# A change to a kernel

A Trainium2 kernel in raw Bass. Each change is traced through the code before it is run; then its result is given, and at the end why.

## The inputs

The reference program's inputs, by name, type and shape:

~~~text
x: int32 [64, 128]
L0_tok_lora_down: float32 [8000, 16]
L0_tok_lora_up: float32 [16, 1024]
L0_attn_A_log: float32 [1024, 16]
L0_attn_D: float32 [1024]
L0_attn_x_proj_w: float32 [64, 1024]
L0_attn_dt_proj_w: float32 [1024, 32]
L0_attn_dt_proj_b: float32 [1024]
L0_ffn_weight: float32 [1024, 1024]
L0_ffn_bias: float32 [1024]
~~~

## The kernel

This version passes the check below. Parts that the changes do not touch are left out, as marked.

~~~python
import concourse.bass as bass
from concourse import mybir
from contextlib import ExitStack
FP32 = mybir.dt.float32
BF16 = mybir.dt.bfloat16
I32 = mybir.dt.int32
U32 = mybir.dt.uint32
ALU = mybir.AluOpType
ACT = mybir.ActivationFunctionType
AX = mybir.AxisListType
P = 128
BATCH, SEQ = 64, 128
VOCAB, RANK = 8000, 16
DIM = 1024
STATE = 16
DTR = 32
XP = DTR + 2 * STATE
KT = DIM // P
GB = 4
GROUPS = BATCH // GB
GT = GB * SEQ
# ... lines 22 to 24 left out
UNITS = STATE * 2
EPS = 1e-5
FP8_MAX = 448.0
EXP_BITS = 0x7F800000
MIN_NORMAL = 2.0 ** -6
ROUND = 1.5 * 2.0 ** 20
WEIGHT_PARTS = (0, 1, 2, 0, 1, 0)
W_X = 0
W_Z = W_X + DIM
W_H = W_Z + DIM
W_D = W_H + DIM
# ... lines 36 to 41 stand in the diff
PREP_AT = {
    0: {11: [("Z", 0)], 16: [("X", 0)], 17: [("U", 0)], 18: [("Z", 1)], 23: [("X", 1)], 24: [("U", 1)]},
# ... lines 44 to 49 stand in the diff
ACT_AFTER = 3
def slot_plan(h, final, prep):
    plan = []
    for u in range(UNITS):
# ... lines 54 to 59 stand in the diff
PLAN_FIRST = slot_plan(0, False, True)
PLAN = [slot_plan(0, True, True), slot_plan(1, True, True)]
# ... lines 62 to 78 stand in the diff
def setup_stage(nc, d, s):
    with ExitStack() as ctx:
        sb = lambda name, shape, dt: ctx.enter_context(nc.sbuf_tensor(name, shape, dt))
        pb = lambda name, shape, dt: ctx.enter_context(nc.psum_tensor(name, shape, dt))
        sem = lambda name: ctx.enter_context(nc.semaphore(name))
        ids = sb("ids", [P, BATCH], I32)
        idf = sb("idf", [P, 3, BATCH], FP32)
        araw = sb("araw", [P, KT, STATE], FP32)
        drow = sb("drow", [RANK, DIM], FP32)
        usum = sb("usum", [RANK, 2], FP32)
        xpw = sb("xpw", [P, KT, XP], FP32)
        dtw = sb("dtw", [DTR, DIM], FP32)
# ... lines 91 to 98 stand in the diff
        p_m = pb("p_mt", [P, 512], FP32)
        p_z = pb("p_z", [P, DIM], FP32)
# ... lines 101 to 107 stand in the diff
            sp.dma_start(w16[:, W_H:W_H + DIM], d["lora_up"]).then_inc(u_in, 16)
            sp.dma_start(xpw[:, :, :], d["xp_wT"].rearrange("(k p) n -> p k n", p=P)).then_inc(w_in, 16)
# ... lines 110 to 120 stand in the diff
        def _(pool):
            nc.gpsimd.memset(s["ident"][:, :], 0.0).then_inc(zero_ok, 1)
# ... lines 123 to 128 stand in the diff
            act.dma_start(araw[:, :, :], d["A_log"].rearrange("(k p) n -> p k n", p=P)).then_inc(a_in, 16)
            act.wait_ge(a_in, 16)
            nc.scalar.activation(s["aneg"][:, :, :], araw[:, :, :], ACT.Exp).then_inc(a_exp, 1)
        @block.tensor
        def _(pe):
            pe.wait_ge(ident_ok, 1)
            pe.wait_ge(uc_ok, 1)
            for k in range(KT):
                last = nc.tensor.transpose(p_ut[:, k * RANK:(k + 1) * RANK], w16[:, W_X + k * P:W_X + (k + 1) * P],
                                           s["ident"][0:RANK, 0:RANK])
            last.then_inc(uct_done, 1)
            pe.wait_ge(uct_ok, 1)
            pe.wait_ge(w_in, 32)
# ... lines 142 to 145 left out
            for k in range(KT):
                last = nc.tensor.matmul(p_m[0:DTR, 0:RANK], xpw[:, k, 0:DTR], uct[:, k, :], start=k == 0, stop=k == KT - 1)
            last.then_inc(m_done, 1)
            pe.wait_ge(m_ok, 1)
            for j in range(2):
                last = nc.tensor.matmul(p_z[0:RANK, j * 512:(j + 1) * 512], mdt[:, :], dtw[:, j * 512:(j + 1) * 512],
                                        start=True, stop=True)
            last.then_inc(z_done, 1)
        @block.vector
        def _(dve):
            chain = [0]
            def link(ins):
# ... lines 158 to 174 stand in the diff
            nc.vector.tensor_tensor(w16[:, W_D:W_D + DIM], w16[:, W_X:W_X + DIM], drow[:, :], ALU.mult)
            dve.wait_ge(m_done, 1)
            nc.vector.tensor_copy(mdt[:, :], p_m[0:DTR, 0:RANK]).then_inc(m_ok, 1)
# ... lines 178 to 196 stand in the diff
        et = sb("et", [STACK, 2, GT], BF16)
        eg = sb("eg", [P, GB, RANK], FP32)
        vsum = sb("vsum", [P, GB], FP32)
        var = sb("var", [P, 5, GB], FP32)
# ... lines 201 to 210 stand in the diff
        bnext = sb("bnext", [P, GB, STATE], FP32)
        bcur = sb("bcur", [P, GB, STATE], FP32)
        cbc = sb("cbc", [P, STATE, GT], FP32)
        zb = sb("zb", [P, 2, GT], FP32)
        ez = sb("ez", [P, 2, GT], FP32)
        ux = sb("ux", [P, 2, GT], FP32)
        dtt = sb("dtt", [P, 2, HT, GT], FP32)
        ut = sb("u_tok", [P, 2, GB, HD], FP32)
        v = sb("v", [P, 2, GB, HD], FP32)
        da = sb("da", [P, NDA, 2, GT], FP32)
        hs = sb("hs", [P, NH, 2 * GT], FP32)
        ps = sb("ps", [P, NP, 2, GT], FP32)
        h2t = sb("h2t", [P, HT, GT], FP32)
# ... lines 224 to 244 stand in the diff
            return slot_no(g, h, kind, arg), slot_side(g, h, kind, arg)
        def jobs(h, u, last):
            got = PREP_AT[h].get(u, [])
            return [] if last and h == 1 else got
        def z_no(g, h, q):
            return q if isinstance(g, int) and g < 0 else g * 4 + (2 + 2 * h + q)
        def unit_no(g, h, u):
            return g * (2 * UNITS) + (h * UNITS + u)
# ... lines 253 to 266 left out
        def _(sp):
            def c_job(g, ahead):
                no, _ = prep_slot(g, 1, "C", 0)
                sp.wait_ge(slot_read, no + 1)
                sp.dma_start(d["c"][bass.ds(ahead, 1), :, :].rearrange("o n t -> (o n) t"),
                             ct[:, :]).then_inc(c_stored, 16)
                sp.wait_ge(c_stored, ahead * 16 + 16)
                for c in range(4):
                    if not (isinstance(g, int) and g < 0):
                        sp.wait_ge(p_ready, unit_no(g, 1, 8 * c + 7) + 1)
                    sp.dma_start(cbc[:, 4 * c:4 * c + 4, :],
                                 d["c"][bass.ds(ahead, 1), 4 * c:4 * c + 4, :].rearrange("o n t -> o (n t)")
                                 .to_broadcast([P, 4 * GT])).then_inc(c_loaded[c], 16)
            def h2_job(g, h, gp, hp):
                for bp in range(2):
                    fno = (gp * 2 + hp) * 2 + bp
                    sp.wait_ge(h2o_ready, fno + 1)
                    sp.dma_start(h2v[:, bass.ds(gp * GB + 2 * bp, 2), hp * HD:(hp + 1) * HD],
                                 h2o[:, bp, :, :]).then_inc(h2_stored[bp], 16)
            def body(g, last):
                if not (isinstance(g, int) and g == 0):
                    h2_job(g, 0, g - 1, 1)
# ... lines 289 to 298 stand in the diff
                sp.wait_ge(h2_stored[bp], 16 * 2 * GROUPS)
        @block.gpsimd
        def _(pool):
            def ids_job(ahead):
                nc.gpsimd.tensor_copy(idcur[:, :], s["idx"][:, bass.ds(ahead * GB, GB)]).then_inc(pool_chain, 1)
            def gather_job():
                for b in range(GB):
                    nc.gpsimd.indirect_dma_start(
                        out=eraw[:, b, :], out_offset=None, in_=d["lora_down"],
                        in_offset=bass.IndirectOffsetOnAxis(ap=idcur[:, b:b + 1], axis=0)).then_inc(gathered, 16)
            def split(src, i, ahead, c):
# ... lines 310 to 313 left out
                nc.gpsimd.tensor_tensor(view[:, :, 0:3, :], times(src, 3), unit(3), ALU.mult).then_inc(pool_chain, 1)
                pool.wait_ge(pool_chain, at + 1)
                nc.gpsimd.tensor_tensor(erest[:, :, :], src, view[:, :, 0, :], ALU.subtract).then_inc(pool_chain, 1)
                pool.wait_ge(pool_chain, at + 2)
                nc.gpsimd.tensor_tensor(view[:, :, 3:5, :], times(erest[:, :, :], 2), unit(2), ALU.mult).then_inc(pool_chain, 1)
                pool.wait_ge(pool_chain, at + 3)
                nc.gpsimd.tensor_tensor(view[:, :, 5, :], erest[:, :, :], view[:, :, 3, :], ALU.subtract).then_inc(est_ready, 1)
                pool.wait_ge(est_ready, ahead * 2 + (i + 1))
            def split_job(ahead):
                pool.wait_ge(gathered, ahead * (16 * GB) + 16 * GB)
                split(eraw[:, :, :], 0, ahead, 1)
            def rstd_job(ahead):
                at = ahead * CHAIN + 4
                pool.wait_ge(var_ready, ahead + 1)
                nc.gpsimd.tensor_tensor(var[:, 1, :], var[:, 0, :], mhalf[:, :], ALU.pow).then_inc(pool_chain, 1)
                pool.wait_ge(pool_chain, at + 1)
                nc.gpsimd.tensor_tensor(var[:, 2, :], var[:, 1, :], var[:, 1, :], ALU.mult).then_inc(pool_chain, 1)
                pool.wait_ge(pool_chain, at + 2)
                nc.gpsimd.tensor_tensor(var[:, 3, :], var[:, 2, :], var[:, 0, :], ALU.mult).then_inc(pool_chain, 1)
                pool.wait_ge(pool_chain, at + 3)
                nc.gpsimd.tensor_tensor(var[:, 2, :], var[:, 3, :], mhalf[:, :], ALU.mult).then_inc(pool_chain, 1)
                pool.wait_ge(pool_chain, at + 4)
                nc.gpsimd.tensor_tensor(var[:, 3, :], var[:, 2, :], c15[:, :], ALU.add).then_inc(pool_chain, 1)
                pool.wait_ge(pool_chain, at + 5)
                nc.gpsimd.tensor_tensor(var[:, 4, :], var[:, 3, :], var[:, 1, :], ALU.mult).then_inc(pool_chain, 1)
                pool.wait_ge(pool_chain, at + 6)
                nc.gpsimd.tensor_tensor(esc[:, :, :], eraw[:, :, :], var[:, 4, :].unsqueeze(2).to_broadcast([P, GB, RANK]),
                                        ALU.mult).then_inc(pool_chain, 1)
                pool.wait_ge(pool_chain, at + 7)
                split(esc[:, :, :], 1, ahead, 11)
            def cmul(g, h, u):
# ... lines 345 to 348 left out
                pool.wait_ge(slot_read, sno + 1)
                b = back(g, h, u, NP)
                if b:
                    pool.wait_ge(r_done, unit_no(*b) + 1)
                nc.gpsimd.tensor_tensor(ps[:, u % NP, :, :], hs[:, u % NH, :].rearrange("p (j t) -> p j t", j=2),
                                        cbc[:, n:n + 1, :].to_broadcast([P, 2, GT]), ALU.mult).then_inc(p_ready, 1)
            def body(g, last):
                for h in range(2):
                    for u in range(UNITS):
                        if h == 1 and u == GATHER_AT and not last:
                            pool.wait_ge(pool_chain, g * CHAIN + (CHAIN + 1))
                        cmul(g, h, u)
                        if last and h == 1:
                            continue
                        if h == 1 and u == GATHER_AT - 1:
                            ids_job(g + 1)
                        if h == 1 and u == GATHER_AT:
                            gather_job()
                        if h == 1 and u == SPLIT_AT:
                            split_job(g + 1)
                        if h == 1 and u == RSTD_AT:
                            rstd_job(g + 1)
# ... lines 371 to 383 stand in the diff
            def softplus_job(g, h, q):
                z = z_no(g, h, q)
                act.wait_ge(z_ready, z + 1)
                nc.scalar.activation(ez[:, :, :], ez[:, :, :], ACT.Exp).then_inc(e_ready, 1)
                act.wait_ge(e_ready, z + 1)
                nc.scalar.activation(ez[:, :, :], ez[:, :, :], ACT.Ln, bias=1.0).then_inc(sp_ready, 1)
            def b_mul(g, h, n):
                b = back(g, h, 2 * n, 4)
                if b:
                    act.wait_ge(slot_full, slot_no(b[0], b[1], "S", b[2] + 1) + 1)
                for i in range(GB):
                    m = nc.scalar.activation(v[:, n % 2, i, :], ut[:, h, i, :], ACT.Copy, scale=bcur[:, i, n:n + 1])
                m.then_inc(v_ready, 1)
            def exp_a(g, h, u):
                n, q = u // 2, u % 2
                b = back(g, h, u, NDA)
                if b:
                    act.wait_ge(slot_read, slot_no(b[0], b[1], "S", b[2]) + 1)
# ... lines 402 to 407 left out
                m.then_inc(da_ready, 1)
            def body(g, last):
                for h in range(2):
                    if h == 0:
                        no = slot_no(g - 1, 1, "C", 0) if not isinstance(g, int) or g > 0 else PROLOGUE.index(("C", 0))
                        act.wait_ge(slot_read, no + 1)
                        if not static(g, 0):
                            act.wait_ge(v_ready, g * (2 * STATE))
                        nc.scalar.activation(bcur[:, :, :], bnext[:, :, :], ACT.Copy).then_inc(bcur_ready, 1)
                        act.wait_ge(bcur_ready, g + 1)
                    if h == 1:
                        no = slot_no(g, 0, "U", 1)
                    else:
                        no = slot_no(g - 1, 1, "U", 1) if not isinstance(g, int) or g > 0 else PROLOGUE.index(("U", 1))
                    act.wait_ge(slot_read, no + 1)
                    for u in range(UNITS):
# ... lines 424 to 429 stand in the diff
                            if u == Z_AT[h][q] + ACT_AFTER:
                                softplus_job(g, h, q)
            nc.scalar.preload_act_table_set("natural_log_exp_and_others")
# ... lines 433 to 439 stand in the diff
            def free_slot(no):
                if isinstance(no, int) and no < 2:
                    return
                pe.wait_ge(slot_read, no - 1)
            def trans(g, h, u):
                n, q = u // 2, u % 2
                no, side = slot_no(g, h, "S", u), slot_side(g, h, "S", u)
                free_slot(no)
                if q == 0:
                    pe.wait_ge(v_ready, g * (2 * STATE) + (h * STATE + n + 1))
# ... lines 450 to 453 left out
                m.then_inc(slot_full, 1)
            def reduce_n(g, h, u):
                n, q = u // 2, u % 2
                pe.wait_ge(p_ready, unit_no(g, h, u) + 1)
                for j in range(2):
                    m = nc.tensor.matmul(yp[:, 2 * q + j, :], ident[:, :], ps[:, u % NP, j, :],
                                         start=False, stop=n == STATE - 1)
                m.then_inc(r_done, 1)
            def residual(g, h, q):
                if not (isinstance(g, int) and g == 0 and h == 0):
                    pe.wait_ge(y_read, g * 4 + (2 * h + q - 1))
                for j in range(2):
# ... lines 466 to 471 stand in the diff
                for b in range(2):
                    for t in range(HT):
                        m = nc.tensor.transpose(slot[:, side, b * HD + t * P:b * HD + (t + 1) * P],
                                                h2t[:, t, (2 * bp + b) * P:(2 * bp + b + 1) * P], ident[:, :])
                m.then_inc(slot_full, 1)
            def prep(g, h, kind, arg, ahead):
                no, side = prep_slot(g, h, kind, arg)
                free_slot(no)
                if kind in "ER":
                    i = int(kind == "R")
                    pe.wait_ge(est_ready, ahead * 2 + (i + 1))
# ... lines 483 to 485 left out
                if kind == "G":
                    pe.wait_ge(slot_read, prep_slot(g, h, "E", 0)[0] + 1)
# ... lines 488 to 490 left out
                if kind == "C":
                    pe.wait_ge(slot_read, prep_slot(g, h, "R", 0)[0] + 1)
# ... lines 493 to 501 left out
                if kind == "U":
                    pe.wait_ge(slot_read, prep_slot(g, h, "X", arg)[0] + 1)
# ... lines 504 to 507 left out
                m.then_inc(slot_full, 1)
            def body(g, last):
                for h in range(2):
                    first = isinstance(g, int) and g == 0 and h == 0
                    for u in range(UNITS):
                        trans(g, h, u)
                        if u in (LAG, LAG + 1):
                            residual(g, h, u - LAG)
                        b = back(g, h, u, LAG)
                        if b:
                            reduce_n(*b)
# ... lines 519 to 531 stand in the diff
            for u in range(UNITS - LAG, UNITS):
                reduce_n(GROUPS - 1, 1, u)
            for bp in range(2):
                no, side = TAIL + bp, bp
# ... lines 536 to 541 stand in the diff
                dve.wait_ge(slot_full, no + 1)
                b = back(g, h, u, NH)
                if b:
                    dve.wait_ge(p_ready, unit_no(*b) + 1)
                nc.vector.tensor_tensor_scan(hs[:, u % NH, :], da[:, u % NDA, :, :].rearrange("p j t -> p (j t)"),
                                             slot[:, side, :], 0.0, ALU.mult, ALU.add).then_inc(slot_read, 1)
            def y_out(g, h, q):
                dve.wait_ge(r_done, unit_no(g, h, UNITS - 2 + q) + 1)
                nc.vector.tensor_copy(h2t[:, 2 * q:2 * q + 2, :], yp[:, 2 * q:2 * q + 2, :]).then_inc(y_read, 1)
            def h2_out(no, side, bp, g, h):
                dve.wait_ge(slot_full, no + 1)
# ... lines 553 to 559 left out
                m.then_inc(slot_read, 1)
            def h2_stats(no, bp, g, h):
                tile = g * GB + 2 * bp
                dve.wait_ge(slot_read, no + 1)
                for b in range(2):
                    nc.vector.bn_stats(s["stats"][:, bass.ds(tile + b, 1), h, :].rearrange("p o f -> p (o f)"), h2o[:, bp, b, :])
                nc.vector.tensor_reduce(s["hmin"][:, bass.ds(tile, 2), h], h2o[:, bp, :, :], AX.X, ALU.min).then_inc(h2o_ready, 1)
            def prep(g, h, kind, arg, ahead):
                no, side = prep_slot(g, h, kind, arg)
                dve.wait_ge(slot_full, no + 1)
                if kind in "ER":
                    m = nc.vector.tensor_copy(et[:, int(kind == "R"), :], slot[:, side, :].bitcast(BF16)[0:STACK, 0:GT])
                if kind == "G":
                    nc.vector.tensor_tensor(eg[:, :, :], slot[:, side, 0:GB * RANK].rearrange("p (b n) -> p b n", b=GB),
                                            eraw[:, :, :], ALU.mult).then_inc(slot_read, 1)
                    dve.wait_ge(slot_read, no + 1)
                    nc.vector.reduce_sum(vsum[:, :], eg[:, :, :], axis=AX.X).then_inc(eg_ok, 1)
                    dve.wait_ge(eg_ok, ahead + 1)
                    nc.vector.tensor_scalar(var[:, 0, :], vsum[:, :], 0.0, EPS, ALU.max, ALU.add).then_inc(var_ready, 1)
# ... lines 579 to 585 left out
                if kind == "Z":
# ... lines 587 to 593 left out
                    m.then_inc(slot_read, 1)
                    dve.wait_ge(slot_read, no + 1)
                    nc.vector.tensor_scalar(ez[:, :, :], zb[:, :, :], 30.0, None, ALU.min).then_inc(z_ready, 1)
# ... lines 597 to 608 left out
                m.then_inc(slot_read, 1)
            def body(g, last):
                for h in range(2):
                    first = isinstance(g, int) and g == 0 and h == 0
                    gp, hp = (g - 1, 1) if h == 0 else (g, 0)
                    for u in range(UNITS):
                        scan(g, h, u)
                        if not first and u in (LAG - 2, LAG - 1):
                            y_out(gp, hp, u - (LAG - 2))
                        if u in F_AT and not first:
                            bp = F_AT[u]
                            h2_out(slot_no(g, h, "F", bp), slot_side(g, h, "F", bp), bp, gp, hp)
# ... lines 621 to 659 stand in the diff
            for bp in range(2):
                h2_out(TAIL + bp, bp, bp, GROUPS - 1, 1)
                h2_stats(TAIL + bp, bp, GROUPS - 1, 1)
def ffn_stage(nc, d, s):
    with ExitStack() as ctx:
        sb = lambda name, shape, dt: ctx.enter_context(nc.sbuf_tensor(name, shape, dt))
        pb = lambda name, shape, dt: ctx.enter_context(nc.psum_tensor(name, shape, dt))
        sem = lambda name: ctx.enter_context(nc.semaphore(name))
# ... lines 668 to 678 left out
        cm = sb("cm", [P, 4], FP32)
        row = sb("row2", [1, P], FP32)
        ones = sb("ones2", [1, P], FP32)
        identb = sb("identb", [P, P], BF16)
        wq = s["wq"]
        brow = sb("brow", [1, 2, DIM], FP32)
        bpart = sb("bpart", [1, 3, DIM], BF16)
        bst = sb("bst", [3, DIM], BF16)
        ones3 = sb("ones3", [3, P], BF16)
# ... lines 688 to 700 left out
        (identb_ok, bias_in, var_ok, std_ok, cm_ok, row_done, max_ok, bc_done, ones_ok, scale_ok, dve_chain, _,
         v_ready, hb_ready, q_ready, qp_ready, qt_ready, acc_ready, o_ready) = (sem("f_" + n) for n in names)
        h2_in = [sem(f"f_h2_in{j}") for j in range(UN)]
        o_out = [sem(f"f_o_out{j}") for j in range(OP)]
        e_done = sem("f_e_done")
        m_ready, w_ready, bpart_ok, bst_in, ones3_ok = (sem("f_" + n) for n in ("m_ready", "w_ready", "bpart_ok", "bst_in", "ones3_ok"))
# ... lines 707 to 714 left out
        def _(sp):
            sp.dma_start(brow[:, 0, :], d["ffn_b"]).then_inc(bias_in, 16)
            sp.wait_ge(bpart_ok, 1)
            for i in range(3):
                sp.dma_start(bst[i:i + 1, :], bpart[:, i, :]).then_inc(bst_in, 16)
            def body(i):
                for j in range(UN):
                    sp.wait_ge(o_ready, i * UN + (j + 1))
                    sp.dma_start(ov[:, bass.ds(i * UN + j, 1), :].rearrange("p o c -> p (o c)"), o[:, j % OP, :]).then_inc(o_out[j % OP], 16)
            turns(nc.sync, body)
            for j in range(OP):
                sp.wait_ge(o_out[j], 16 * (BATCH // OP))
        @block.gpsimd
        def _(pool):
            def body(i):
                for j in range(UN):
# ... lines 731 to 733 left out
                    nc.gpsimd.tensor_tensor(w[:, j % 2, :], v[:, j % 2, :], m[:, j % 2, :], ALU.add).then_inc(w_ready, 1)
            turns(nc.gpsimd, body)
        @block.scalar
        def _(act):
            def load(i, j):
                act.dma_start(h2[:, j, :], h2v[:, bass.ds(i * UN + j, 1), :].rearrange("p o c -> p (o c)")).then_inc(h2_in[j], 16)
# ... lines 740 to 774 left out
        def _(pe):
            pe.wait_ge(cm_ok, 1)
            nc.tensor.transpose(p_m[0:1, 0:P], cm[:, 0:1], s["ident"][:, :]).then_inc(row_done, 1)
            pe.wait_ge(ones_ok, 1)
            pe.wait_ge(max_ok, 1)
            nc.tensor.matmul(p_m[:, P:P + 1], ones[0:1, :], row[0:1, 0:1], start=True, stop=True).then_inc(bc_done, 1)
# ... lines 781 to 788 left out
            def products(i, j):
# ... lines 790 to 792 left out
                for n in range(2):
# ... lines 794 to 796 left out
                    if static(i, 0) and j == 0 and n == 0:
                        pe.wait_ge(bst_in, 48)
                        pe.wait_ge(ones3_ok, 1)
# ... lines 800 to 810 left out
        def _(dve):
            chain = [0]
            def link(ins):
                chain[0] += 1
                ins.then_inc(dve_chain, 1)
                dve.wait_ge(dve_chain, chain[0])
            part = s["stats"][:, :, :, :].rearrange("p b h (a c) -> p b (h a) c", c=3)
# ... lines 818 to 824 left out
            nc.vector.tensor_scalar(ms[:, 1, :], ms[:, 0, :], 1.0 / DIM, EPS, ALU.mult, ALU.add).then_inc(var_ok, 1)
# ... lines 826 to 830 left out
            link(nc.vector.tensor_tensor(ext[:, 1, :], mean[:, :], ext[:, 1, :], ALU.subtract))
            link(nc.vector.tensor_tensor(ext[:, 0, :], ext[:, 0, :], ext[:, 1, :], ALU.max))
            link(nc.vector.tensor_tensor(ext[:, 0, :], ext[:, 0, :], rstd[:, :], ALU.mult))
            nc.vector.reduce_max(cm[:, 0:1], ext[:, 0, :], axis=AX.X).then_inc(cm_ok, 1)
            nc.vector.memset(ones[:, :], 1.0).then_inc(ones_ok, 1)
            nc.vector.tensor_copy(identb[:, :], s["ident"][:, :]).then_inc(identb_ok, 1)
            dve.wait_ge(row_done, 1)
            nc.vector.reduce_max(row[0:1, 0:1], p_m[0:1, 0:P], axis=AX.X).then_inc(max_ok, 1)
            dve.wait_ge(bc_done, 1)
            link(nc.vector.tensor_scalar(cm[:, 1:2], p_m[:, P:P + 1], 1e-12, 1.0 / FP8_MAX, ALU.max, ALU.mult))
            link(nc.vector.reciprocal(cm[:, 2:3], cm[:, 1:2]))
# ... lines 842 to 855 stand in the diff
                    dve.wait_ge(m_ready, i * UN + j)
                nc.vector.tensor_scalar(e[:, :].bitcast(I32), v[:, j % 2, :].bitcast(I32), EXP_BITS, None,
                                        ALU.bitwise_and).then_inc(e_done, 1)
            def constant(i, j):
                dve.wait_ge(e_done, i * UN + (j + 1))
                nc.vector.tensor_scalar(m[:, j % 2, :], e[:, :], MIN_NORMAL, ROUND, ALU.max, ALU.mult).then_inc(m_ready, 1)
            def rounded(i, j):
                dve.wait_ge(w_ready, i * UN + (j + 1))
                if not (static(i, 0) and j < 2):
                    dve.wait_ge(qp_ready, i * UN + (j - 1))
                nc.vector.tensor_tensor(q[:, j % 2, :], w[:, j % 2, :], m[:, j % 2, :], ALU.subtract).then_inc(q_ready, 1)
            def output(i, j):
                dve.wait_ge(acc_ready, i * UN + (j + 1))
                if not (static(i, 0) and j < OP):
                    dve.wait_ge(o_out[j % OP], i * (16 * UN // OP) + 16 * (j // OP))
                nc.vector.scalar_tensor_tensor(o[:, j % OP, :], acc[:, j % 2, :], cm[:, 3:4], h2[:, j, :],
                                               ALU.mult, ALU.add).then_inc(o_ready, 1)
            def body(i):
                for j in range(UN):
                    exponent(i, j)
                    if not (static(i, 0) and j < 1):
# ... lines 877 to 882 stand in the diff
            turns(nc.vector, body)
            rounded(TURNS - 1, UN - 1)
            output(TURNS - 1, UN - 3)
            output(TURNS - 1, UN - 2)
            output(TURNS - 1, UN - 1)
def build(nc, d):
    d["h2"] = nc.dram_tensor("h2_scratch", (BATCH * SEQ, DIM), FP32, kind="Internal").ap()
    d["c"] = nc.dram_tensor("c_scratch", (GROUPS, STATE, GT), FP32, kind="Internal").ap()
    with ExitStack() as ctx:
        s = {}
        for name, shape, dt in (
                ("ident", [P, P], FP32),
                ("winv", [P, 1], FP32),
# ... lines 896 to 907 stand in the diff
def kernel(x, L0_tok_lora_down, L0_tok_lora_up, L0_attn_A_log, L0_attn_D, L0_attn_x_proj_w, L0_attn_dt_proj_w,
           L0_attn_dt_proj_b, L0_ffn_weight, L0_ffn_bias):
    import numpy as np
    import concourse.bacc as bacc
    from concourse.bass_utils import run_bass_kernel_spmd
    arrays = {
        "x": np.ascontiguousarray(np.asarray(x).T),
        "lora_down": np.ascontiguousarray(L0_tok_lora_down),
# ... lines 916 to 934 left out
~~~

## The check

Each version is built for the chip and then run in the instruction-level simulator with its race detector on. The run must end, and the outputs must be finite and agree with the reference within bounds. A version can fail by a data race, a semaphore race, a deadlock, NaN or inf, wrong values, a read of memory that it has not written, or a refusal by the build. The simulator fills memory that was never written with NaN and refuses most reads of bytes that still belong to an earlier tile.

## Change 1, to the kernel above

~~~diff
--- before.py
+++ after.py
@@ -36,6 +36,7 @@
 W_G = W_D + DIM
 W_BC = W_G + RANK
 W_COLS = W_BC + 2 * STATE
+FOLD = 8
 LAG = 3
 NDA, NH, NP = 4, 4, 4
 F_AT = {6: 0, 9: 1}
@@ -44,6 +45,11 @@
     1: {7: [("E", 0)], 8: [("G", 0)], 12: [("R", 0)], 13: [("C", 0)], 14: [("Z", 0)], 18: [("X", 0)],
         19: [("U", 0)], 20: [("Z", 1)], 24: [("X", 1)], 25: [("U", 1)]},
 }
+W_MAX_AT = {3 * k + 1: k for k in range(KT)}
+W_BC_AT = {27: 0, 29: 1}
+W_ROUND_AT = {
+    0: {4: 0, 13: 1, 21: 2, 27: 3}, 1: {3: 4, 11: 5, 18: 6, 25: 7}}
+W_LATE = 3
 PROLOGUE = [("E", 0), ("G", 0), ("R", 0), ("C", 0), ("Z", 0), ("X", 0), ("U", 0), ("Z", 1), ("X", 1), ("U", 1)]
 GATHER_AT, SPLIT_AT, RSTD_AT = 2, 5, 9
 Z_AT = {h: {q: u for u, jobs in PREP_AT[h].items() for kind, q in jobs if kind == "Z"} for h in (0, 1)}
@@ -54,6 +60,8 @@
         plan.append(("S", u))
         if final and u in F_AT:
             plan.append(("F", F_AT[u]))
+        if not final and u in W_BC_AT:
+            plan.append(("M", W_BC_AT[u]))
         if prep:
             plan += PREP_AT[h].get(u, [])
     return plan
@@ -62,17 +70,17 @@
 PLAN_LAST = slot_plan(1, True, False)
 N0 = len(PROLOGUE)
 NG = len(PLAN[0]) + len(PLAN[1])
-assert N0 % 2 == 0 and NG % 2 == 0 and UNITS % NP == 0 and UNITS % NH == 0 and UNITS % NDA == 0
+assert len(PLAN_FIRST) == len(PLAN[0]) and N0 % 2 == 0 and NG % 2 == 0 and UNITS % NP == 0 and UNITS % NH == 0 and UNITS % NDA == 0
 def static(g, value):
     return isinstance(g, int) and g == value
 def slot_at(g, h, kind, arg):
     if static(g, 0) and h == 0:
-        return 2 + PLAN_FIRST.index((kind, arg))
+        return PLAN_FIRST.index((kind, arg))
     if static(g, GROUPS - 1) and h == 1:
         return len(PLAN[0]) + PLAN_LAST.index((kind, arg))
     return (len(PLAN[0]) if h else 0) + PLAN[h].index((kind, arg))
 def slot_no(g, h, kind, arg):
-    return g * NG + (N0 - 2 + slot_at(g, h, kind, arg))
+    return g * NG + (N0 + slot_at(g, h, kind, arg))
 def slot_side(g, h, kind, arg):
     return slot_at(g, h, kind, arg) % 2
 TAIL = slot_no(GROUPS - 1, 1, "S", UNITS - 1) + 1
@@ -91,8 +99,8 @@
         uct = sb("uct", [P, KT, RANK], FP32)
         mdt = sb("mdt", [DTR, RANK], FP32)
         w16 = sb("w16", [RANK, W_COLS], FP32)
-        rest = sb("rest", [RANK, W_COLS], FP32)
-        part = sb("part", [RANK, 3, W_COLS], BF16)
+        wide = sb("wide", [RANK * FOLD, W_COLS // FOLD], FP32)
+        part = sb("part", [RANK * FOLD, 3, W_COLS // FOLD], BF16)
         p_ut = pb("p_ut", [P, 512], FP32)
         p_g = pb("p_g", [P, 512], FP32)
         p_bc = pb("p_bc", [P, 512], FP32)
@@ -101,7 +109,7 @@
         ids_in, u_in, a_in, w_in, d_in = (sem(n) for n in ("ids_in", "u_in", "a_in", "w_in", "d_in"))
         ident_ok, zero_ok, uc_ok, uct_done, uct_ok = (sem(n) for n in ("ident_ok", "zero_ok", "uc_ok", "uct_done", "uct_ok"))
         m_done, m_ok, z_done, part_ok, stacked = (sem(n) for n in ("m_done", "m_ok", "z_done", "part_ok", "stacked"))
-        a_exp, dve_chain = sem("a_exp"), sem("dve_chain")
+        a_exp, dve_chain, idx_ok, w16_ok, wide_in = (sem(n) for n in ("a_exp", "dve_chain", "idx_ok", "w16_ok", "wide_in"))
         block = ctx.enter_context(nc.Block())
         @block.sync
         def _(sp):
@@ -110,11 +118,14 @@
             sp.dma_start(dtw[:, :], d["dt_wT"]).then_inc(w_in, 16)
             sp.dma_start(drow[:, :], d["D"].to_broadcast([RANK, DIM])).then_inc(d_in, 16)
             sp.dma_start(s["dtb"][:, :], d["dt_b"]).then_inc(d_in, 16)
+            sp.wait_ge(w16_ok, 1)
+            sp.dma_start(wide[:, :], w16[:, :].rearrange("r (f c) -> r f c", f=FOLD)).then_inc(wide_in, 16)
             for i in range(3):
                 sp.wait_ge(part_ok, i + 1)
                 for c, which in enumerate(WEIGHT_PARTS):
                     if which == i:
-                        sp.dma_start(s["wst"][c * RANK:(c + 1) * RANK, :], part[:, i, :]).then_inc(stacked, 16)
+                        sp.dma_start(s["wst"][c * RANK:(c + 1) * RANK, :].rearrange("r (f c) -> r f c", f=FOLD),
+                                     part[:, i, :]).then_inc(stacked, 16)
             sp.wait_ge(stacked, 16 * len(WEIGHT_PARTS))
             sp.wait_ge(d_in, 32)
         @block.gpsimd
@@ -123,6 +134,13 @@
             pool.wait_ge(zero_ok, 1)
             nc.gpsimd.affine_select(out=s["ident"][:, :], in_=s["ident"][:, :], compare_op=ALU.not_equal, fill=1.0,
                                     base=0, pattern=[[-1, P]], channel_multiplier=1).then_inc(ident_ok, 1)
+            pool.wait_ge(idx_ok, 1)
+            nc.gpsimd.tensor_copy(s["idcur"][:, :], s["idx"][:, 0:GB]).then_inc(s["pool_chain"], 1)
+            pool.wait_ge(s["pool_chain"], 1)
+            for b in range(GB):
+                nc.gpsimd.indirect_dma_start(
+                    out=s["eraw"][:, b, :], out_offset=None, in_=d["lora_down"],
+                    in_offset=bass.IndirectOffsetOnAxis(ap=s["idcur"][:, b:b + 1], axis=0)).then_inc(s["gathered"], 16)
         @block.scalar
         def _(act):
             act.dma_start(ids[:, :], d["x"]).then_inc(ids_in, 16)
@@ -158,17 +176,17 @@
                 chain[0] += 1
                 ins.then_inc(dve_chain, 1)
                 dve.wait_ge(dve_chain, chain[0])
+            dve.wait_ge(ids_in, 16)
+            link(nc.vector.tensor_copy(idf[:, 0, :], ids[:, :]))
+            link(nc.vector.tensor_scalar(idf[:, 1, :], idf[:, 0, :], 0.0, float(VOCAB), ALU.is_lt, ALU.mult))
+            link(nc.vector.tensor_tensor(idf[:, 2, :], idf[:, 0, :], idf[:, 1, :], ALU.add))
+            nc.vector.tensor_scalar(s["idx"][:, :], idf[:, 2, :], 0.0, float(VOCAB - 1), ALU.max, ALU.min).then_inc(idx_ok, 1)
             dve.wait_ge(u_in, 16)
             link(nc.vector.reduce_sum(usum[:, 0:1], w16[:, W_H:W_H + DIM], axis=AX.X))
             link(nc.vector.tensor_scalar(usum[:, 1:2], usum[:, 0:1], -1.0 / DIM, None, ALU.mult))
             nc.vector.tensor_scalar(w16[:, W_X:W_X + DIM], w16[:, W_H:W_H + DIM], usum[:, 1:2], None, ALU.add).then_inc(uc_ok, 1)
             dve.wait_ge(uct_done, 1)
             nc.vector.tensor_copy(uct[:, :, :], p_ut[:, 0:KT * RANK].rearrange("p (k n) -> p k n", k=KT)).then_inc(uct_ok, 1)
-            dve.wait_ge(ids_in, 16)
-            link(nc.vector.tensor_copy(idf[:, 0, :], ids[:, :]))
-            link(nc.vector.tensor_scalar(idf[:, 1, :], idf[:, 0, :], 0.0, float(VOCAB), ALU.is_lt, ALU.mult))
-            link(nc.vector.tensor_tensor(idf[:, 2, :], idf[:, 0, :], idf[:, 1, :], ALU.add))
-            nc.vector.tensor_scalar(s["idx"][:, :], idf[:, 2, :], 0.0, float(VOCAB - 1), ALU.max, ALU.min)
             dve.wait_ge(a_exp, 1)
             nc.vector.tensor_scalar(s["aneg"][:, :, :], s["aneg"][:, :, :], -1.0, None, ALU.mult)
             dve.wait_ge(d_in, 32)
@@ -178,19 +196,19 @@
             nc.vector.tensor_scalar(w16[:, W_G:W_G + RANK], p_g[0:RANK, 0:RANK], 1.0 / DIM, None, ALU.mult)
             nc.vector.tensor_copy(w16[:, W_BC:W_COLS], p_bc[0:RANK, 0:2 * STATE])
             dve.wait_ge(z_done, 1)
-            link(nc.vector.tensor_copy(w16[:, W_Z:W_Z + DIM], p_z[0:RANK, :]))
-            nc.vector.tensor_copy(part[:, 0, :], w16[:, :]).then_inc(part_ok, 1)
+            nc.vector.tensor_copy(w16[:, W_Z:W_Z + DIM], p_z[0:RANK, :]).then_inc(w16_ok, 1)
+            dve.wait_ge(wide_in, 16)
+            nc.vector.tensor_copy(part[:, 0, :], wide[:, :]).then_inc(part_ok, 1)
             dve.wait_ge(part_ok, 1)
-            link(nc.vector.tensor_tensor(rest[:, :], w16[:, :], part[:, 0, :], ALU.subtract))
-            nc.vector.tensor_copy(part[:, 1, :], rest[:, :]).then_inc(part_ok, 1)
+            link(nc.vector.tensor_tensor(wide[:, :], wide[:, :], part[:, 0, :], ALU.subtract))
+            nc.vector.tensor_copy(part[:, 1, :], wide[:, :]).then_inc(part_ok, 1)
             dve.wait_ge(part_ok, 2)
-            nc.vector.tensor_tensor(part[:, 2, :], rest[:, :], part[:, 1, :], ALU.subtract).then_inc(part_ok, 1)
+            nc.vector.tensor_tensor(part[:, 2, :], wide[:, :], part[:, 1, :], ALU.subtract).then_inc(part_ok, 1)
 def scan_stage(nc, d, s):
     with ExitStack() as ctx:
         sb = lambda name, shape, dt: ctx.enter_context(nc.sbuf_tensor(name, shape, dt))
         pb = lambda name, shape, dt: ctx.enter_context(nc.psum_tensor(name, shape, dt))
         sem = lambda name: ctx.enter_context(nc.semaphore(name))
-        eraw = sb("eraw", [P, GB, RANK], FP32)
         esc = sb("esc", [P, GB, RANK], FP32)
         erest = sb("erest", [P, GB, RANK], FP32)
         est = sb("est", [P, 2, GB, STACK], BF16)
@@ -201,10 +219,10 @@
         mhalf = sb("mhalf", [P, GB], FP32)
         c15 = sb("c15", [P, GB], FP32)
         one = sb("one", [P, 1], FP32)
-        idcur = sb("idcur", [P, GB], U32)
         ct = sb("ct", [STATE, GT], FP32)
         identb = sb("identb1", [P, P], BF16)
-        wabs = sb("wabs", [P, 8], FP32)
+        wabs = sb("wabs", [P, KT + 2], FP32)
+        wk = sb("wk", [P, DIM], FP32)
         wexp = sb("wexp", [P, DIM], FP32)
         wrow = sb("wrow", [1, P], FP32)
         ones = sb("ones1", [1, P], FP32)
@@ -224,21 +242,20 @@
         h2o = sb("h2o", [P, 2, 2, HD], FP32)
         slot = pb("slot", [P, 2, 2 * GT], FP32)
         yp = pb("yp", [P, HT, GT], FP32)
-        names = ("da_ready v_ready slot_full slot_read p_ready r_done y_read est_ready gathered z_ready e_ready "
+        names = ("da_ready v_ready slot_full slot_read p_ready r_done y_read est_ready z_ready e_ready "
                  "sp_ready dt_ready var_ready bcur_ready h2_stored c_stored h2o_ready zero_ok").split()
-        (da_ready, v_ready, slot_full, slot_read, p_ready, r_done, y_read, est_ready, gathered, z_ready, e_ready,
+        (da_ready, v_ready, slot_full, slot_read, p_ready, r_done, y_read, est_ready, z_ready, e_ready,
          sp_ready, dt_ready, var_ready, bcur_ready, h2_stored0, c_stored, h2o_ready, zero_ok) = (sem(n) for n in names)
-        pool_chain, dve_chain, eg_ok, mhalf_ok, w_in, wmax_col, wmax_row, wmax_one, wmax_bc, ones_ok, wq_ok = (
-            sem(n) for n in ("pool_chain", "dve_chain1", "eg_ok", "mhalf_ok", "w_in1", "wmax_col", "wmax_row",
-                             "wmax_one", "wmax_bc", "ones_ok1", "wq_ok"))
+        dve_chain, eg_ok, mhalf_ok, w_in, wabs_done, wmax_col, wq_ok = (
+            sem(n) for n in ("dve_chain1", "eg_ok", "mhalf_ok", "w_in1", "wabs_done", "wmax_col", "wq_ok"))
+        pool_chain, gathered, eraw, idcur = (s[n] for n in ("pool_chain", "gathered", "eraw", "idcur"))
         h2_stored = [h2_stored0, sem("h2_stored1")]
         c_loaded = [sem(f"c_loaded{c}") for c in range(4)]
         block = ctx.enter_context(nc.Block())
         h2v = d["h2"].rearrange("(b p) c -> p b c", p=P)
+        wkv = d["ffn_wT"].rearrange("(k p) n -> k p n", p=P)
         ident, wst = s["ident"], s["wst"]
         CHAIN = 14
-        wraw = [ring[:, :, :, :].rearrange("p a b c -> p (a b c)").rearrange("p (k n) -> p k n", n=DIM)
-                for ring in (v, ps)]
         def prep_slot(g, h, kind, arg):
             if isinstance(g, int) and g < 0:
                 return PROLOGUE.index((kind, arg)), PROLOGUE.index((kind, arg)) % 2
@@ -289,10 +306,11 @@
                 h2_job(g, 1, g, 0)
                 if not last:
                     c_job(g, g + 1)
-            wv = d["ffn_wT"].rearrange("(a k p) n -> a p k n", p=P, a=2)
-            for i in range(2):
-                sp.dma_start(wraw[i], wv[i]).then_inc(w_in, 16)
             c_job(-1, 0)
+            for k in range(KT):
+                if k:
+                    sp.wait_ge(wabs_done, k)
+                sp.dma_start(wk[:, :], wkv[k]).then_inc(w_in, 16)
             groups(nc.sync, body)
             h2_job(GROUPS, 0, GROUPS - 1, 1)
             for bp in range(2):
@@ -371,13 +389,9 @@
             nc.gpsimd.memset(mhalf[:, :], -0.5)
             nc.gpsimd.memset(one[:, :], 1.0)
             nc.gpsimd.memset(c15[:, :], 1.5).then_inc(mhalf_ok, 1)
-            ids_job(0)
-            pool.wait_ge(pool_chain, 1)
-            gather_job()
             pool.wait_ge(mhalf_ok, 1)
             split_job(0)
             rstd_job(0)
-            pool.wait_ge(wq_ok, KT)
             groups(nc.gpsimd, body)
         @block.scalar
         def _(act):
@@ -424,6 +438,10 @@
                         if u % 2 == 0:
                             b_mul(g, h, u // 2)
                         exp_a(g, h, u)
+                        if last and u in W_ROUND_AT[h]:
+                            k = W_ROUND_AT[h][u]
+                            act.wait_ge(*((wq_ok, k) if k else (wabs_done, KT)))
+                            act.dma_start(wk[:, :], wkv[k]).then_inc(w_in, 16)
                         if last and h == 1:
                             continue
                         for q in range(2):
@@ -433,7 +451,6 @@
             for q in range(2):
                 softplus_job(-1, 1, q)
             act.wait_ge(zero_ok, 1)
-            act.wait_ge(wq_ok, KT)
             groups(nc.scalar, body)
         @block.tensor
         def _(pe):
@@ -466,6 +483,15 @@
                     c = (h * HT + 2 * q + j) * P
                     nc.tensor.matmul(yp[:, 2 * q + j, :], wst[:, W_H + c:W_H + c + P], et[:, 0, :], start=True, stop=False)
                     nc.tensor.matmul(yp[:, 2 * q + j, :], wst[:, W_D + c:W_D + c + P], et[:, 1, :], start=False, stop=False)
+            def max_turn(i):
+                no, side = slot_no(0, 0, "M", i), slot_side(0, 0, "M", i)
+                free_slot(no)
+                if i == 0:
+                    pe.wait_ge(wmax_col, 1)
+                    nc.tensor.transpose(slot[0:1, side, 0:P], wabs[:, KT:KT + 1], ident[:, :]).then_inc(slot_full, 1)
+                else:
+                    pe.wait_ge(slot_read, slot_no(0, 0, "M", 0) + 1)
+                    nc.tensor.matmul(slot[:, side, 0:1], ones[0:1, :], wrow[0:1, 0:1], start=True, stop=True).then_inc(slot_full, 1)
             def h2_trans(no, side, bp, yno):
                 free_slot(no)
                 pe.wait_ge(y_read, yno)
@@ -519,13 +545,10 @@
                         if u in F_AT and not first:
                             bp = F_AT[u]
                             h2_trans(slot_no(g, h, "F", bp), slot_side(g, h, "F", bp), bp, g * 4 + 2 * h)
+                        if first and u in W_BC_AT:
+                            max_turn(W_BC_AT[u])
                         for kind, arg in jobs(h, u, last):
                             prep(g, h, kind, arg, g + 1)
-            pe.wait_ge(ones_ok, 1)
-            pe.wait_ge(wmax_col, 1)
-            nc.tensor.transpose(yp[0:1, 0, 0:P], wabs[:, 2:3], ident[:, :]).then_inc(wmax_row, 1)
-            pe.wait_ge(wmax_one, 1)
-            nc.tensor.matmul(yp[:, 1, 0:1], ones[0:1, :], wrow[0:1, 0:1], start=True, stop=True).then_inc(wmax_bc, 1)
             for kind, arg in PROLOGUE:
                 prep(-1, 1, kind, arg, 0)
             groups(nc.tensor, body)
@@ -536,6 +559,34 @@
                 h2_trans(no, side, bp, 4 * GROUPS)
         @block.vector
         def _(dve):
+            chain = [0]
+            def link(ins):
+                chain[0] += 1
+                ins.then_inc(dve_chain, 1)
+                dve.wait_ge(dve_chain, chain[0])
+            def weight_max(k):
+                dve.wait_ge(w_in, 16 * (k + 1))
+                nc.vector.tensor_reduce(wabs[:, k:k + 1], wk[:, :], AX.X, ALU.max, apply_absolute_value=True).then_inc(wabs_done, 1)
+                if k == KT - 1:
+                    dve.wait_ge(wabs_done, KT)
+                    nc.vector.reduce_max(wabs[:, KT:KT + 1], wabs[:, 0:KT], axis=AX.X).then_inc(wmax_col, 1)
+            def max_out(i):
+                no, side = slot_no(0, 0, "M", i), slot_side(0, 0, "M", i)
+                dve.wait_ge(slot_full, no + 1)
+                if i == 0:
+                    nc.vector.reduce_max(wrow[0:1, 0:1], slot[0:1, side, 0:P], axis=AX.X).then_inc(slot_read, 1)
+                else:
+                    nc.vector.tensor_scalar(s["winv"][:, :], slot[:, side, 0:1], 1e-12, 1.0 / FP8_MAX, ALU.max,
+                                            ALU.mult).then_inc(slot_read, 1)
+                    dve.wait_ge(slot_read, no + 1)
+                    nc.vector.reciprocal(wabs[:, KT + 1:KT + 2], s["winv"][:, :])
+            def round_weight(k):
+                dve.wait_ge(w_in, 16 * (KT + k + 1))
+                link(nc.vector.tensor_scalar(wk[:, :], wk[:, :], wabs[:, KT + 1:KT + 2], None, ALU.mult))
+                link(nc.vector.tensor_scalar(wexp[:, :].bitcast(I32), wk[:, :].bitcast(I32), EXP_BITS, None, ALU.bitwise_and))
+                link(nc.vector.tensor_scalar(wexp[:, :], wexp[:, :], MIN_NORMAL, ROUND, ALU.max, ALU.mult))
+                link(nc.vector.tensor_tensor(wk[:, :], wk[:, :], wexp[:, :], ALU.add))
+                nc.vector.tensor_tensor(s["wq"][:, k, :], wk[:, :], wexp[:, :], ALU.subtract).then_inc(wq_ok, 1)
             def scan(g, h, u):
                 no, side = slot_no(g, h, "S", u), slot_side(g, h, "S", u)
                 dve.wait_ge(da_ready, unit_no(g, h, u) + 1)
@@ -621,39 +672,21 @@
                         if u - 1 in F_AT and not first:
                             bp = F_AT[u - 1]
                             h2_stats(slot_no(g, h, "F", bp), bp, gp, hp)
+                        if first and u in W_MAX_AT:
+                            weight_max(W_MAX_AT[u])
+                        if first and u in W_BC_AT:
+                            max_out(W_BC_AT[u])
+                        if last and u - W_LATE in W_ROUND_AT[h]:
+                            round_weight(W_ROUND_AT[h][u - W_LATE])
                         for kind, arg in jobs(h, u, last):
                             prep(g, h, kind, arg, g + 1)
             nc.vector.tensor_copy(identb[:, :], ident[:, :])
-            nc.vector.memset(ones[:, :], 1.0).then_inc(ones_ok, 1)
+            nc.vector.memset(ones[:, :], 1.0)
             for c in range(NDA):
                 z0 = nc.vector.memset(da[:, c, :, :].rearrange("p j (b t) -> p (j b) t", t=SEQ)[:, :, 0:1], 0.0)
             z0.then_inc(zero_ok, 1)
-            chain = [0]
-            def link(ins):
-                chain[0] += 1
-                ins.then_inc(dve_chain, 1)
-                dve.wait_ge(dve_chain, chain[0])
-            dve.wait_ge(w_in, 32)
-            for i in range(2):
-                link(nc.vector.tensor_reduce(wabs[:, i:i + 1], wraw[i], AX.XY, ALU.max, apply_absolute_value=True))
-            nc.vector.tensor_tensor(wabs[:, 2:3], wabs[:, 0:1], wabs[:, 1:2], ALU.max).then_inc(wmax_col, 1)
-            dve.wait_ge(wmax_row, 1)
-            nc.vector.reduce_max(wrow[0:1, 0:1], yp[0:1, 0, 0:P], axis=AX.X).then_inc(wmax_one, 1)
-            dve.wait_ge(wmax_bc, 1)
-            link(nc.vector.tensor_scalar(s["winv"][:, :], yp[:, 1, 0:1], 1e-12, 1.0 / FP8_MAX, ALU.max, ALU.mult))
-            link(nc.vector.reciprocal(wabs[:, 3:4], s["winv"][:, :]))
-            def round_weight(k):
-                wk = wraw[k // 4][:, k % 4, :]
-                link(nc.vector.tensor_scalar(wk, wk, wabs[:, 3:4], None, ALU.mult))
-                link(nc.vector.tensor_scalar(wexp[:, :].bitcast(I32), wk.bitcast(I32), EXP_BITS, None, ALU.bitwise_and))
-                link(nc.vector.tensor_scalar(wexp[:, :], wexp[:, :], MIN_NORMAL, ROUND, ALU.max, ALU.mult))
-                link(nc.vector.tensor_tensor(wk, wk, wexp[:, :], ALU.add))
-                nc.vector.tensor_tensor(s["wq"][:, k, :], wk, wexp[:, :], ALU.subtract).then_inc(wq_ok, 1)
-                dve.wait_ge(wq_ok, k + 1)
-            for i, (kind, arg) in enumerate(PROLOGUE):
+            for kind, arg in PROLOGUE:
                 prep(-1, 1, kind, arg, 0)
-                if i < KT:
-                    round_weight(i)
             groups(nc.vector, body)
             for q in range(2):
                 y_out(GROUPS - 1, 1, q)
@@ -842,14 +875,15 @@
             link(nc.vector.tensor_tensor(cm[:, 3:4], cm[:, 1:2], s["winv"][:, :], ALU.mult))
             link(nc.vector.tensor_scalar(sc[:, :], rstd[:, :], cm[:, 2:3], None, ALU.mult))
             nc.vector.scalar_tensor_tensor(nb[:, :], mean[:, :], -1.0, sc[:, :], ALU.mult, ALU.mult).then_inc(scale_ok, 1)
-            nc.vector.memset(ones3[:, :], 1.0).then_inc(ones3_ok, 1)
-            link(nc.vector.reciprocal(cm[:, 2:3], cm[:, 3:4]))
-            dve.wait_ge(bias_in, 16)
-            link(nc.vector.tensor_scalar(brow[:, 0, :], brow[:, 0, :], cm[0:1, 2:3], None, ALU.mult))
-            link(nc.vector.tensor_copy(bpart[:, 0, :], brow[:, 0, :]))
-            link(nc.vector.tensor_tensor(brow[:, 1, :], brow[:, 0, :], bpart[:, 0, :], ALU.subtract))
-            link(nc.vector.tensor_copy(bpart[:, 1, :], brow[:, 1, :]))
-            nc.vector.tensor_tensor(bpart[:, 2, :], brow[:, 1, :], bpart[:, 1, :], ALU.subtract).then_inc(bpart_ok, 1)
+            def bias_parts():
+                nc.vector.memset(ones3[:, :], 1.0).then_inc(ones3_ok, 1)
+                link(nc.vector.reciprocal(cm[:, 2:3], cm[:, 3:4]))
+                dve.wait_ge(bias_in, 16)
+                link(nc.vector.tensor_scalar(brow[:, 0, :], brow[:, 0, :], cm[0:1, 2:3], None, ALU.mult))
+                link(nc.vector.tensor_copy(bpart[:, 0, :], brow[:, 0, :]))
+                link(nc.vector.tensor_tensor(brow[:, 1, :], brow[:, 0, :], bpart[:, 0, :], ALU.subtract))
+                link(nc.vector.tensor_copy(bpart[:, 1, :], brow[:, 1, :]))
+                nc.vector.tensor_tensor(bpart[:, 2, :], brow[:, 1, :], bpart[:, 1, :], ALU.subtract).then_inc(bpart_ok, 1)
             def exponent(i, j):
                 dve.wait_ge(v_ready, i * UN + (j + 1))
                 if not (static(i, 0) and j == 0):
@@ -877,6 +911,8 @@
                         gi, gj = (i, j - 1) if j >= 1 else (i - 1, UN - 1)
                         rounded(gi, gj)
                     constant(i, j)
+                    if static(i, 0) and j == 0:
+                        bias_parts()
                     if not (static(i, 0) and j < 3):
                         gi, gj = (i, j - 3) if j >= 3 else (i - 1, j + UN - 3)
                         output(gi, gj)
@@ -896,12 +932,16 @@
                 ("stats", [P, BATCH, 2, 6], FP32),
                 ("hmax", [P, BATCH, 2], FP32),
                 ("hmin", [P, BATCH, 2], FP32),
+                ("idcur", [P, GB], U32),
+                ("eraw", [P, GB, RANK], FP32),
                 ("idx", [P, BATCH], U32),
                 ("wst", [STACK, W_COLS], BF16),
                 ("wq", [P, KT, DIM], BF16),
                 ("dtb", [P, KT], FP32),
                 ("aneg", [P, KT, STATE], FP32)):
             s[name] = ctx.enter_context(nc.sbuf_tensor("s_" + name, shape, dt))
+        for name in ("pool_chain", "gathered"):
+            s[name] = ctx.enter_context(nc.semaphore(name))
         setup_stage(nc, d, s)
         scan_stage(nc, d, s)
         ffn_stage(nc, d, s)
~~~

### Trace

1. The diff, in order.
   - Constants: `FOLD`, `W_MAX_AT`, `W_BC_AT`, `W_ROUND_AT`, `W_LATE`. `slot_plan` puts ("M", 0) and ("M", 1) into the first half-group, and `slot_at`/`slot_no` lose the 2 offset.
   - Setup: `rest` is replaced by `wide` [128, 518], and `part` is folded the same way. New semaphores are `idx_ok`, `w16_ok`, `wide_in`. The first gather moves here, and `idcur`, `eraw`, `pool_chain`, `gathered` become shared.
   - Scan: new `wk` buffer, `wabs` is 10 wide, and `wraw` is gone. `ones_ok`, `wmax_row`, `wmax_one`, `wmax_bc` are gone. SP streams 8 tiles for the maximum, and ACT streams 8 more in the last group.
   - Scan, PE and DVE: the PE block before the prologue (`pe.wait_ge(ones_ok, 1)` and the four lines after it) is removed. `max_turn`, `max_out`, `weight_max`, `round_weight` run inside the bodies.
   - FFN: bias splitting moves behind the first `constant`.

2. Do the slot numbers still agree? PLAN_FIRST has 32 S, 2 M and 6 preps, so 40 entries. PLAN[0] has 32 + 2 F + 6 = 40. M 0 follows S 27 at index 34, so its number is 44 and its side 0. M 1 follows S 28 and S 29 at index 37, number 47, side 1. `free_slot(44)` waits `slot_read` >= 43, so slots 0 to 42 are read, and 42 was the last holder of side 0. PE and DVE both place M before `jobs`, and W_BC_AT shares no u with PREP_AT[0]. Each `max_out` increments `slot_read` once. The count closes.

3. Can the maximum pass deadlock? SP runs `c_job(-1, 0)`, then loads tile 0, then waits `wabs_done` k before tile k. DVE does `weight_max(k)` at u = 1, 4, ..., 22. Tile 7 finishes at u = 22 and gives `wmax_col`; PE asks for it at u = 27, after `trans(27)`. SP reaches its `body(0)` before DVE produces any h2 output. No cycle. `w_in` goes 16, 32, ..., 128, each load issued after the earlier one was consumed, so no two increments can meet one wait.

4. The rounding pass: ACT issues tile 0 at h 0, u 4 after `wabs_done` 8, and DVE waits `w_in` 16 * 9 = 144 at u 7. Tile 1 is issued at u 13 after `wq_ok` 1. Tile 4 is issued at h 1, u 3 after `wq_ok` 4, which comes from h 0, u 30. Tile 7 is issued at u 25 and rounded at u 28, with `w_in` at 256. ACT's `exp_a(u)` needs DVE only at u - 4, and each round ACT waits for stands at a unit whose `exp_a` ACT has already issued, so DVE can always reach it. Each load overwrites `wk` only after the reading instruction completed. The shared `link` counter advances once per link in traced order, so its waits hold too.

5. Setup folding: W_COLS = 4096 + 16 + 32 = 4144, and 4144 / 8 = 518. The SBUF side of each DMA steps one partition in dim 0 and stays in the row in later dims. `w16_ok` sits on the last writer of `w16`; VectorE is strict FIFO, so the columns it wrote earlier are in, and the `W_H` columns that the DMA wrote are in by VectorE's earlier wait for `u_in`. `wide` is overwritten only after `part_ok` 1. The gather waits `idx_ok` and `pool_chain` 1, and `split_job(0)` waits `gathered` >= 64, which is the full count of all four. This closes.

6. Space in the scan: shared tensors come to 30,356 bytes (`wq` 16,384, `wst` 8,288, `stats` 3,072, the rest 2,612). Scan tensors come to 176,300 with `wk`, taking STACK as 96 and HD as 512 from their uses. The total of 206,656 stays under about 212,800 by about 6 KiB. PSUM is unchanged at 4 + 4 banks.

7. Which waits left with the removed PE block? `pe.wait_ge(ones_ok, 1)` and `pe.wait_ge(wmax_col, 1)`, plus the wait on `wmax_one`. `ones_ok` followed `nc.vector.tensor_copy(identb[:, :], ident[:, :])` on DVE, so it covered two buffers, `ones` and `identb`.
   - `ones`: read first in `max_turn(1)`, behind `slot_read` of M 0 + 1, which DVE increments long after the memset. Ordered.
   - `identb`: still written by DVE at the start of this block, without an increment. Who orders its PE reader?

8. The reader: `prep(-1, 1, "E", 0, 0)` is now PE's first prologue work. Slot 0 passes `free_slot` by its early return. The only printed wait is `pe.wait_ge(est_ready, ahead * 2 + (i + 1))`, that is `est_ready` >= 1. The transposes themselves are in lines left out (483 to 485). `est` is BF16, DVE reads the result as `slot[...].bitcast(BF16)[0:STACK, 0:GT]`, and `identb` is the scan's only BF16 identity, with no other printed reader. A bf16 transpose of `est` therefore takes `identb`.

9. Does `est_ready` carry DVE's copy indirectly? Pool's path to it is three memsets, `mhalf_ok` (Pool's own), `gathered` (DMA), `pool_chain` (Pool's own), then the last subtract of `split`. No printed wait on that path is on a DVE increment of this block. Pool's first printed DVE wait is `var_ready` in `rstd_job`, after E. `zero_ok` is also behind the copy, but only ACT waits it. The setup's `idx_ok` precedes the copy and says nothing about it. So PE's read of `identb` and DVE's write have no edge between them. On the clock the copy probably wins, since Pool has several instructions to run first, but the Trainium skill says engines synchronise only through semaphores.

10. Same question for other removed waits: Pool and ACT drop `wq_ok` KT, which protected `v` and `ps` while they held raw weights; those aliases are gone. `wabs[:, KT + 1]` is written by an unincremented `reciprocal` and read as a pointer scalar in group 15, after many completed and waited DVE instructions. Closed.

11. FFN: `exponent(0, 0)` and `constant(0, 0)` need nothing from PE. `bias_parts` then gives `bpart_ok`, SP sends three rows, and PE waits `bst_in` 48. `cm[:, 2:3]` is rewritten after the linked `sc` read. Closed.

12. Weighing: numbering, streaming, folding and space hold. One fault stands: the deletion of `pe.wait_ge(ones_ok, 1)` also removed the only printed edge from the `identb` copy to the first bf16 transpose. It holds on every schedule as a missing order, although the bytes are likely in place in time. The reader sits in unprinted lines, which leaves a little doubt. The forecast is a data race on `identb` between DVE and PE.

Verdict before the run: it fails with a data race (chance of passing: 17 in 100).

### Result

The version failed with a data race.

~~~text
RaceCondition: Single-core race (core 0)
READ(identb1) without proper synchronization with prior op WRITE(identb1) which is DVE instruction #19, but this READ is only synchronized with DVE instructions through #18.
Prior Instruction I-5938 : DVE TensorCopy out=[dt.bfloat16@identb1_set:[[128, 128], [1, 128]]] in=[dt.float32@s_ident_set:[[128, 128], [1, 128]]] 
Current Instruction I-2695 :  PE Matmult wait:S[est_ready]>=1 out=[dt.bfloat16@slot_set:[[4096, 96], [1, 128]]] in=[dt.bfloat16@identb1_set:[[128, 128], [1, 128]], dt.bfloat16@est_set:[[768, 128], [1, 96]]] start_tensor_calc=True stop_tensor_calc=True is_transpose=True tile_size=(128, 128) tile_position=(0, 0) 
~~~

## Trying a fix

Steps 7 to 9 found it: DVE #19 is the `identb` copy, #18 the last setup subtract, and `est_ready` >= 1 carries no scan increment. `zero_ok` follows both the `identb` copy and the `ones` memset, so PE needs only that wait before its prologue.

~~~diff
--- before.py
+++ after.py
@@ -550,4 +550,5 @@
                         for kind, arg in jobs(h, u, last):
                             prep(g, h, kind, arg, g + 1)
+            pe.wait_ge(zero_ok, 1)
             for kind, arg in PROLOGUE:
                 prep(-1, 1, kind, arg, 0)
~~~

The wait puts every PE instruction of the prologue and groups behind the `identb` copy and the `ones` memset. DVE reaches `zero_ok` without any wait, so no cycle forms; ACT's wait for the same count stays valid, and no semaphore or tensor is added. The risk is a later fault in the slot turns, weight streaming or FFN order that this early stop hid. Their printed counts close, so a pass is likely. Chance of passing: 84 in 100.

The patched version passed the check.

The run confirms that the one added wait cures the race and builds no deadlock; the patched version was not run on a chip. The cause's "carries no scan increment" is too wide: `est_ready` is itself a Pool increment of the scan, and what it lacks is a DVE increment from the scan. `zero_ok` also holds PE behind four `da` memsets that its prologue does not need. An increment on the `ones` memset would leave them out, at one semaphore more.

## Why change 1 failed

Before the change PE waited for `ones_ok`, incremented by the `ones` memset that follows the copy on DVE's FIFO queue, so that wait alone was enough for both buffers. The waits for `wmax_col` and `wmax_one` in the same removed block were also for DVE increments behind the copy, so the copy lost its order only because all three left PE's path to the prologue. The deciding rule, from the Trainium skill's overview, is that engines synchronise only through semaphores and unsynchronised access is a real hazard.

On a chip. The missing edge is real there, but the copy would likely finish first, so whether a run is harmed is unclear; not run.

The trace in hindsight. Steps 7 to 9 decided it, and they hold. Step 12 is wrong that the deleted `pe.wait_ge(ones_ok, 1)` was the only printed edge: `pe.wait_ge(wmax_col, 1)` and `pe.wait_ge(wmax_one, 1)`, deleted with it, each ordered the `identb` copy too. Step 8 inferred the operand from types because lines 483 to 485 are left out; the message settles it with `identb1_set` and `est_set`. STACK as 96, taken from uses in step 6, agrees with the message's `[1, 96]` and row of 768 (2 * 4 * 96). Recounted, 30,356 + 176,300 = 206,656, and slots 44 and 47 hold. Step 4's "`exp_a(u)` needs DVE only at u - 4" rests partly on left-out lines 402 to 407; the patched version's pass shows that no hang follows. No second fault showed once the wait was in.

To carry over. When a change deletes a block that contained a wait, list every earlier access that the wait also ordered, here the write of `identb` besides that of `ones`, and find another ordering path to each later access that conflicts with it.
